# A change to a kernel

A Trainium2 kernel in Tile for eight cores. Each change is traced through the code before it is run; then its result is given, and at the end why.

## The inputs

From the reference program:

~~~python
kernel_name = 'mk_flamingo_gated_d1_seqx_r8_9386bf'
~~~

The reference program's inputs, by name, type and shape, before any split over the cores:

~~~text
x: bfloat16 [64, 64, 256]
ctx_1024: bfloat16 [64, 64, 128]
g_xattn: bfloat16 [1]
g_ffn: bfloat16 [1]
L0_xattn_Wq: bfloat16 [256, 256]
L0_xattn_bq: bfloat16 [256]
L0_xattn_Wk: bfloat16 [128, 256]
L0_xattn_bk: bfloat16 [256]
L0_xattn_Wv: bfloat16 [128, 256]
L0_xattn_bv: bfloat16 [256]
L0_xattn_Wkv_dca: bfloat16 [128, 512]
L0_xattn_bkv_dca: bfloat16 [512]
L0_xattn_qn_w: bfloat16 [16]
L0_xattn_qn_b: bfloat16 [16]
L0_xattn_kn_w: bfloat16 [16]
L0_xattn_kn_b: bfloat16 [16]
L0_xattn_kn_dca_w: bfloat16 [16]
L0_xattn_kn_dca_b: bfloat16 [16]
L0_xattn_Wo: bfloat16 [256, 256]
L0_xattn_bo: bfloat16 [256]
L0_ffn_gate_weight: bfloat16 [8, 256]
L0_ffn_w_gate: bfloat16 [8, 176, 256]
L0_ffn_w_up: bfloat16 [8, 176, 256]
L0_ffn_w_down: bfloat16 [8, 256, 176]
L0_ffn_sw_gate: bfloat16 [352, 256]
L0_ffn_sw_up: bfloat16 [352, 256]
L0_ffn_sw_down: bfloat16 [256, 352]
~~~

## The kernel

This version passes the check below. Lines that stand in the diff are not repeated here, as marked.

~~~python
import numpy as np
import ml_dtypes
from concourse import mybir
BF = mybir.dt.bfloat16
F32 = mybir.dt.float32
I32 = mybir.dt.int32
ACT = mybir.ActivationFunctionType
OP = mybir.AluOpType
AX = mybir.AxisListType
CORES = ("core_a", "core_b", "hbm")
WSZ = 880 + 512
def input_shard_spec():
    return {
        "x": (CORES, None, None),
        "ctx_1024": (CORES, None, None),
        "L0_ffn_w_gate": (CORES, None, None),
        "L0_ffn_w_up": (CORES, None, None),
        "L0_ffn_w_down": (CORES, None, None),
        "L0_ffn_sw_gate": (CORES, None),
        "L0_ffn_sw_up": (CORES, None),
        "L0_ffn_sw_down": (None, CORES),
    }
def _bf(a):
    return np.ascontiguousarray(a.astype(np.float32)).astype(ml_dtypes.bfloat16)
def _consts():
    ident = np.eye(128)
    j = np.arange(128) % 64
    ind = np.zeros((128, 128))
    ind[0] = j < 48
    ind[1] = j >= 48
    ones = np.zeros((128, 128))
    ones[0] = 1.0
    mask = np.stack([j < 48, j >= 48], 1).astype(np.float32)
    p = np.arange(128)
    tab = np.zeros((128, 10))
    tab[:, 0], tab[:, 1] = 1.0, 0.25
    for par in range(2):
        on = ((p // 16) % 2 == par).astype(np.float32)
        for i, sc in enumerate([4.0, 1.0, 4.0, 1.0]):
            tab[:, 2 + 4 * par + i] = sc * on
    pack = np.concatenate([ind, ones, mask, tab], 1)
    neg = np.zeros((2, 16, 2, 16, 2, 64))
    keys = np.arange(64)
    for ih in range(2):
        for jj in range(16):
            for w in range(2):
                neg[ih, jj, w, jj, ih, (keys >= 48) == (w == 1)] = -1.0
    return _bf(ident), _bf(pack), _bf(neg.reshape(64, 2048))
def kernel(tc, ins, outs):
    nc = tc.nc
    out = outs[0]
    x, ctx = ins["x"], ins["ctx_1024"]
    W = {k[3:]: v for k, v in ins.items() if k.startswith("L0_")}
    c_id, c_pk, c_ng = _consts()
    d_id = nc.inline_tensor(c_id, name="kident")
    d_pk = nc.inline_tensor(c_pk, name="kpack")
    d_ng = nc.inline_tensor(c_ng, name="kneg")
    cw_dram = nc.dram_tensor("cw_scratch", [2, 2048], BF)
    with (
        tc.sbuf_pool(name="wp", bufs=1) as wp,
        tc.sbuf_pool(name="ap", bufs=1) as ap,
        tc.sbuf_pool(name="sp", bufs=2) as sp,
        tc.psum_pool(name="pm", bufs=1) as pm,
    ):
        def a2():
            return pm.tile([128, 2, 512], F32, name="a2", tag="a2", bufs=3)
        def tpt():
            return pm.tile([128, 1024], BF, name="tp", tag="tp", bufs=1)
        def tpf():
            return pm.tile([128, 512], F32, name="tpf", tag="tp", bufs=1)
        def act_():
            return pm.tile([128, 1024], BF, name="ac", tag="ac", bufs=1)
        def acf():
            return pm.tile([128, 512], F32, name="acf", tag="ac", bufs=1)
        x_sb = ap.tile([128, 4, 256], BF, name="x_sb")
        xr = x[:, :, :].rearrange("(t b) s d -> (b s) t d", b=2)
        c_sb = ap.tile([128, 4, 128], BF, name="c_sb")
        identt = wp.tile([128, 128], BF, name="ident")
        ident = identt[:]
        wkv = wp.tile([128, 2, 512], BF, name="wkv")
        wq = wp.tile([128, 2, 256], BF, name="wq")
        pk = wp.tile([128, 268], BF, name="pk")
        ind, ones, maskc = pk[:, 0:128], pk[:, 128:256], pk[:, 256:258]
        nc.sync.dma_start(out=x_sb[:, 0:2, :], in_=xr[:, 0:2, :])
        nc.scalar.dma_start(out=c_sb[:], in_=ctx[:, :, :].rearrange("(t b) s d -> (b s) t d", b=2))
        nc.gpsimd.dma_start(out=identt[:], in_=d_id[:, :])
        nc.sync.dma_start(out=wkv[:, 0, 0:256], in_=W["xattn_Wk"][:, :])
        nc.scalar.dma_start(out=wkv[:, 1, :], in_=W["xattn_Wkv_dca"][:, :])
        nc.sync.dma_start(out=wkv[:, 0, 256:512], in_=W["xattn_Wv"][:, :])
# ... lines 90 to 95 stand in the diff
        nc.vector.memset(eps_hd[:], 16e-6)
        ball = wp.tile([128, 16, 3, 16], BF, name="ball")
        nc.vector.memset(ball[:], 0.0)
        bo = wp.tile([128, 256], BF, name="bo")
        nc.vector.memset(bo[:], 0.0)
        ctxm = ap.tile([128, 2, 8, 64], BF, name="ctxm")
        nc.vector.memset(ctxm[:], 0.0)
        nc.gpsimd.dma_start(out=ball[0:1, 0:8, 1:3, :], in_=W["xattn_bk"][:].rearrange("(o h t d) -> o h t d", o=1, h=8, t=2))
        nc.gpsimd.dma_start(out=ball[0:1, 8:16, 1:3, :], in_=W["xattn_bv"][:].rearrange("(o h t d) -> o h t d", o=1, h=8, t=2))
        bd = W["xattn_bkv_dca"][:].rearrange("(o t h d) -> o t h d", o=1, t=2, h=16)
        nc.gpsimd.dma_start(out=ball[1:2, :, 1, :], in_=bd[:, 0, :, :])
        nc.gpsimd.dma_start(out=ball[0:1, :, 0, :], in_=W["xattn_bq"][:].rearrange("(o h d) -> o h d", o=1, h=16))
        nc.gpsimd.dma_start(out=pk[:], in_=d_pk[:, :])
        nc.gpsimd.dma_start(out=ball[1:2, :, 2, :], in_=bd[:, 1, :, :])
        raw = wp.tile([128, 6], BF, name="raw")
# ... lines 111 to 118 stand in the diff
            nc.sync.dma_start(out=wn1[:, m, :], in_=W["ffn_" + a][0, 0:128, :])
            nc.sync.dma_start(out=wn2[0:48, m, :], in_=W["ffn_" + a][0, 128:176, :])
            nc.sync.dma_start(out=wn2[48:92, m, :], in_=W["ffn_" + b][:, :])
        wdn = wp.tile([128, 2, 220], BF, name="wdn")
        nc.sync.dma_start(out=wdn[:, :, 0:176], in_=W["ffn_w_down"][0, :, :].rearrange("(k p) f -> p k f", p=128))
        nc.sync.dma_start(out=wdn[:, :, 176:220], in_=W["ffn_sw_down"][:, :].rearrange("(k p) f -> p k f", p=128))
        gw = wp.tile([8, 256], BF, name="gw")
        nc.sync.dma_start(out=gw[:], in_=W["ffn_gate_weight"][:, :])
        wo = wp.tile([128, 2, 256], BF, name="wo")
        for c in range(2):
            nc.sync.dma_start(out=wo[64 * c:64 * c + 64, :, :], in_=W["xattn_Wo"][128 * c:128 * c + 128, :].rearrange("(k p) n -> p k n", p=64))
        negsel = wp.tile([64, 2048], BF, name="negsel")
        nc.gpsimd.dma_start(out=negsel[:], in_=d_ng[:, :])
        gb = wp.tile([128, 2], BF, name="gb")
        nc.gpsimd.dma_start(out=gb[:, 0:1], in_=ins["g_xattn"][:].partition_broadcast(128))
        nc.gpsimd.dma_start(out=gb[:, 1:2], in_=ins["g_ffn"][:].partition_broadcast(128))
        nc.gpsimd.dma_start(out=bo[0:1, :], in_=W["xattn_bo"][:].rearrange("(o n) -> o n", o=1))
        maxT = ap.tile([64, 4, 64], BF, name="maxT")
        vaug = ap.tile([128, 8, 8, 34], BF, name="vaug")
        mkf = wp.tile([128, 2], F32, name="mkf")
        nc.gpsimd.tensor_copy(out=mkf[:], in_=maskc)
        for i in range(2):
            nc.gpsimd.tensor_copy(
# ... lines 142 to 307 stand in the diff
                for bb in range(2):
                    for i in range(4):
                        b, ih, im = 2 * t + bb, i // 2, i % 2
                        nc.tensor.matmul(
# ... lines 312 to 323 stand in the diff
            for c in range(2):
                for bb in range(2):
                    for par in range(2):
                        for i in range(4):
                            b, ih, im = 2 * t + bb, i // 2, i % 2
                            nc.tensor.matmul(
# ... lines 330 to 350 stand in the diff
                c, im, par = hh // 4, (hh // 2) % 2, hh % 2
                for bb in range(2):
                    for ih in range(2):
                        nc.tensor.matmul(
                            s[64 * bb:64 * bb + 64, ih, hh * 34:hh * 34 + 34],
# ... lines 356 to 361 stand in the diff
            cn = sp.tile([128, 2, 2, 8, 16], BF, name="cn", tag="cn")
            for w in range(2):
                nc.vector.tensor_tensor(
                    out=cn[:, w, :, :, :], in0=v[:, :, :, 16 * w:16 * w + 16],
# ... lines 366 to 372 stand in the diff
                for w in range(2):
                    nc.tensor.matmul(s[:, k * 128:(k + 1) * 128], lhsT=cn[:, w, k, :, :].rearrange("p a b -> p (a b)"), rhs=ident, start=(w == 0), stop=(w == 1))
            nc.scalar.copy(out=ctxT[:, :, t * 128:(t + 1) * 128], in_=s[:, 0:256].rearrange("p (k n) -> p k n", k=2))
            nc.tensor.matmul(s[:, 256:512], lhsT=ones, rhs=bo[:], start=True, stop=False)
            for k in range(2):
                nc.tensor.matmul(s[:, 256:512], lhsT=ctxT[:, k, t * 128:(t + 1) * 128], rhs=wo[:, k, :], start=False, stop=(k == 1))
            nc.vector.scalar_tensor_tensor(out=x1[:, t, :], in0=s[:, 256:512], scalar=tg[:, 0:1], in1=x_sb[:, t, :], op0=OP.mult, op1=OP.add)
        x2T = ap.tile([128, 2, 512], BF, name="x2T")
        xlT = ap.tile([128, 2, 512], BF, name="xlT")
        cwb = ap.tile([128, 2, 8, 256], BF, name="cwb")
        def rsqrt_newton(r, v, eps):
            vh = sp.tile([128, 2], F32, name="vh", tag="vh")
            ve = sp.tile([128, 2], F32, name="ve", tag="ve")
            t = sp.tile([128, 2], F32, name="nt_", tag="nt_")
            nc.vector.tensor_scalar(out=ve[:], in0=v, scalar1=eps, scalar2=None, op0=OP.add)
            nc.vector.tensor_scalar(out=vh[:], in0=ve[:], scalar1=-0.5, scalar2=None, op0=OP.mult)
            nc.vector.tensor_scalar(out=r.bitcast(I32), in0=ve[:].bitcast(I32), scalar1=1, scalar2=None, op0=OP.arith_shift_right)
            nc.vector.tensor_scalar(out=r.bitcast(I32), in0=r.bitcast(I32), scalar1=-1, scalar2=0x5F3759DF, op0=OP.mult, op1=OP.add)
            for _ in range(3):
                nc.vector.tensor_tensor(out=t[:], in0=r, in1=r, op=OP.mult)
                nc.vector.tensor_tensor(out=t[:], in0=t[:], in1=vh[:], op=OP.mult)
# ... lines 394 to 400 stand in the diff
                last_exp.append(nc.scalar.activation(out=rs[:], in_=rs[:], func=ACT.Exp, scale=-0.5))
            else:
                rsqrt_newton(rs[:], mv[:, :, 1], 1e-5)
            ps, pl = tpt(), act_()
            for i in range(2):
                t = 2 * h + i
                xh = sp.tile([128, 256], BF, name="xh", tag="xh")
                nc.vector.tensor_scalar(out=xh[:], in0=x1[:, t, :], scalar1=mv[:, i, 0:1], scalar2=rs[:, i:i + 1], op0=OP.subtract, op1=OP.mult)
                for k in range(2):
                    nc.tensor.transpose(ps[:, k * 256 + i * 128:k * 256 + (i + 1) * 128], xh[:, k * 128:(k + 1) * 128], ident)
                xf = sp.tile([128, 256], F32, name="xf", tag="xf")
                nc.gpsimd.tensor_scalar(out=xf[:], in0=x1[:, t, :], scalar1=mv[:, i, 0:1], scalar2=rs[:, i:i + 1], op0=OP.subtract, op1=OP.mult)
                xl = sp.tile([128, 256], BF, name="xl", tag="xl")
                nc.gpsimd.tensor_tensor(out=xl[:], in0=xf[:], in1=xh[:], op=OP.subtract)
                for k in range(2):
                    nc.tensor.transpose(pl[:, k * 256 + i * 128:k * 256 + (i + 1) * 128], xl[:, k * 128:(k + 1) * 128], ident)
            nc.vector.tensor_copy(out=x2T[:, :, h * 256:(h + 1) * 256], in_=ps[:, 0:512].rearrange("p (k n) -> p k n", k=2))
            nc.scalar.copy(out=xlT[:, :, h * 256:(h + 1) * 256], in_=pl[:, 0:512].rearrange("p (k n) -> p k n", k=2))
        def route(h):
            lg = tpf()
            for i in range(2):
                t = 2 * h + i
                n = 0
                for src in (x2T, xlT):
                    for k in range(2):
                        nc.tensor.matmul(lg[:, i * 8:i * 8 + 8], lhsT=src[:, k, t * 128:(t + 1) * 128], rhs=gwT[:, k, :], start=(n == 0), stop=(n == 3))
                        n += 1
            lgv = lg[:, 0:16].rearrange("p (t e) -> p t e", e=8)
            sh = [128, 2, 8]
            m8 = sp.tile(sh, F32, name="m8", tag="m8")
            for i in range(2):
                nc.vector.max(out=m8[:, i, :], in_=lgv[:, i, :])
            ls = sp.tile(sh, F32, name="ls", tag="ls")
            nc.vector.tensor_tensor(out=ls[:], in0=lgv, in1=m8[:, :, 0:1].broadcast_to(sh), op=OP.subtract)
            mk = sp.tile(sh, F32, name="mk", tag="mk")
            nc.vector.tensor_tensor(out=mk[:], in0=lgv, in1=m8[:, :, 1:2].broadcast_to(sh), op=OP.is_ge)
            th = sp.tile(sh, F32, name="th", tag="th")
            nc.scalar.activation(out=th[:], in_=ls[:], func=ACT.Tanh, scale=0.5)
            den = sp.tile(sh, F32, name="den", tag="den")
            nc.vector.tensor_scalar(out=den[:], in0=th[:], scalar1=-1.0, scalar2=1.0, op0=OP.mult, op1=OP.add)
            nc.vector.reciprocal(out=den[:], in_=den[:])
            ee = sp.tile(sh, F32, name="ee", tag="ee")
            nc.vector.scalar_tensor_tensor(out=ee[:], in0=th[:], scalar=1.0, in1=den[:], op0=OP.add, op1=OP.mult)
            zz = sp.tile([128, 2], F32, name="zz", tag="zz")
            nc.vector.tensor_reduce(out=zz[:], in_=ee[:], axis=AX.X, op=OP.add)
            em = sp.tile(sh, F32, name="em", tag="em")
            nc.vector.tensor_tensor(out=em[:], in0=ee[:], in1=mk[:], op=OP.mult)
            z2 = sp.tile([128, 2], F32, name="z2", tag="z2")
            nc.vector.tensor_reduce(out=z2[:], in_=em[:], axis=AX.X, op=OP.add)
            nc.vector.scalar_tensor_tensor(out=z2[:], in0=zz[:], scalar=1e-20, in1=z2[:], op0=OP.mult, op1=OP.add)
            nc.vector.reciprocal(out=z2[:], in_=z2[:])
            cw = sp.tile(sh, BF, name="cw", tag="cw")
            nc.vector.tensor_tensor(out=cw[:], in0=em[:], in1=z2[:].unsqueeze(2).broadcast_to(sh), op=OP.mult)
            cwp = tpt()
            for i in range(2):
                nc.tensor.transpose(cwp[0:8, i * 128:(i + 1) * 128], cw[:, i, :], ident)
            cwT = sp.tile([8, 256], BF, name="cwT", tag="cwT")
# ... lines 458 to 471 stand in the diff
        route(0)
        ln2(1)
        route(1)
        hT = ap.tile([128, 2, 8, 2, 256], BF, name="hT")
        accs = []
        def gate_up(h, n, ps):
            e0, second = 2 * (n // 2), n % 2
            f, off = (92, 128) if second else (128, 0)
            for m in range(2):
                for j in range(2):
                    for k in range(2):
                        o = (2 * m + k) * 220 + off
                        nc.tensor.matmul(ps[0:f, m, j * 256:(j + 1) * 256], lhsT=every_w[:, e0 + j, o:o + f], rhs=x2T[:, k, h * 256:(h + 1) * 256], start=(k == 0), stop=(k == 1))
            sg = sp.tile([128, 512], BF, name="sg", tag="sg")
            nc.scalar.activation(out=sg[0:f, :], in_=ps[0:f, 0, :], func=ACT.Silu)
            nc.vector.tensor_tensor(out=hT[0:f, h, n, :, :].rearrange("p j n -> p (j n)"), in0=sg[0:f, :], in1=ps[0:f, 1, :], op=OP.mult)
        def down(h, n):
            e0, second = 2 * (n // 2), n % 2
            f, r, off = (92, 48, 1136) if second else (128, 128, 880)
            nc.vector.tensor_tensor(out=hT[0:r, h, n, :, :], in0=hT[0:r, h, n, :, :], in1=cwb[0:r, h, e0:e0 + 2, :], op=OP.mult)
            for j in range(2):
                for i in range(2):
                    nc.tensor.matmul(
                        accs[h][:, i * 256:(i + 1) * 256], lhsT=hT[0:f, h, n, j, i * 128:(i + 1) * 128],
                        rhs=every_w[0:f, e0 + j, off:off + 256], start=(n == 0 and j == 0 and i == 0),
                        stop=(n == 7 and j == 1 and i == 1), skip_group_check=True,
                    )
        mine = ap.tile([128, 4, 256], BF, name="mine")
        every = [ap.tile([128, 8, 512], BF, name=f"every{h}") for h in range(2)]
        ov = out[:, :, :].rearrange("b s d -> (b s) d").rearrange("(r h i p) d -> h p r i d", p=128, i=2, h=2)
        seq = [(h, n) for h in range(2) for n in range(8)]
        plan = {4: 1, 5: 1, 6: 1, 7: 1, 8: 2, 9: 2, 10: 2, 11: 1, 12: 1, 13: 1, 14: 1, 15: 2}
        done = 0
        with tc.collective(replica_groups=[list(range(8))], shared_outs=[e[:] for e in every], sems=2) as cc:
            recvs = cc.sems
            def finish(h):
                for i in range(2):
                    t = 2 * h + i
                    nc.vector.scalar_tensor_tensor(out=mine[:, t, :], in0=accs[h][:, i * 256:(i + 1) * 256], scalar=tg[:, 1:2], in1=x1[:, t, :], op0=OP.mult, op1=OP.add)
                cc.remote_dma_broadcast_einops(every[h][:], mine[:, 2 * h:2 * h + 2, :].rearrange("p t n -> p (t n)"), remote_sem=recvs[h], repeat="R p f -> S p R f")
                cc.wait_inc(recvs[h], 16, acquire=[every[h][:]])
                for i in range(2):
                    (nc.sync if i else nc.scalar).dma_start(out=ov[h][:, :, i, :], in_=every[h][:, :, i * 256:(i + 1) * 256])
            for s, (h, n) in enumerate(seq):
                gate_up(h, n, a2())
                for _ in range(plan.get(s, 0)):
                    dh, dn = seq[done]
                    if dn == 0:
                        accs.append(acf() if dh == 0 else tpf())
                    down(dh, dn)
                    done += 1
                    if dn == 7:
                        finish(dh)
            assert done == 15 or done == 16, done
            while done < 16:
                down(*seq[done])
                done += 1
                if done == 16:
                    finish(1)
~~~

## The check

Each version is built for the chip and then run in the instruction-level simulator with its race detector on. The run must end, and the outputs must be finite and agree with the reference within bounds. A version can fail by a data race, a semaphore race, a deadlock, NaN or inf, wrong values, a read of memory that it has not written, or a refusal by the build. The simulator fills memory that was never written with NaN and refuses most reads of bytes that still belong to an earlier tile. Tile gives a tile its slot at its first write; tiles of one tag take their slots in the order in which the code first writes them, while other ready work may be reordered; a deadlock over slots is found when the kernel is built.

## Change 1, to the kernel above

~~~diff
--- before.py
+++ after.py
@@ -90,6 +90,8 @@
         nc.scalar.dma_start(out=wq[:], in_=W["xattn_Wq"][:, :].rearrange("(k p) n -> p k n", p=128))
         nc.scalar.preload_act_table_set("natural_log_exp_and_others")
         nc.sync.dma_start(out=x_sb[:, 2:4, :], in_=xr[:, 2:4, :])
+        warm = wp.tile([128, 512], BF, name="warm")
+        nc.vector.memset(warm[:], 0.0)
         eps_ln = wp.tile([128, 1], F32, name="eps_ln")
         nc.vector.memset(eps_ln[:], 1e-5)
         eps_hd = wp.tile([128, 1], F32, name="eps_hd")
@@ -111,8 +113,6 @@
         for i, n in enumerate(["qn_w", "qn_b", "kn_w", "kn_b", "kn_dca_w", "kn_dca_b"]):
             (nc.sync if i < 3 else nc.gpsimd).dma_start(out=raw[:, i:i + 1], in_=W["xattn_" + n][:].partition_broadcast(8))
         lnc = wp.tile([128, 10], F32, name="lnc")
-        nc.vector.tensor_tensor(out=lnc[:, 0:6], in0=raw[:], in1=pk[:, 258:264], op=OP.mult)
-        nc.vector.tensor_tensor(out=lnc[:, 6:10], in0=raw[:, 2:6], in1=pk[:, 264:268], op=OP.mult)
         wn1 = wp.tile([128, 2, 256], BF, name="wn1")
         wn2 = wp.tile([92, 2, 256], BF, name="wn2")
         for m, (a, b) in enumerate([("w_gate", "sw_gate"), ("w_up", "sw_up")]):
@@ -142,166 +142,180 @@
                 out=vaug[:, :, :, 32 + i].rearrange("p b h -> p (b h)").unsqueeze(2),
                 in_=maskc[:, i:i + 1].unsqueeze(1).broadcast_to([128, 64, 1]),
             )
+        xnT = ap.tile([128, 2, 512], BF, name="xnT")
+        kblk = ap.tile([128, 2, 2, 4, 2, 64], BF, name="kblk")
+        qT = ap.tile([128, 2, 512], BF, name="qT")
+        wkc = wp.tile([128, 2, 256], BF, name="wkc")
+        wqc = wp.tile([128, 2, 256], BF, name="wqc")
+        bcs = wp.tile([128, 16, 2], F32, name="bcs")
+        bc = wp.tile([128, 16, 2, 16], BF, name="bc")
+        tg = wp.tile([128, 2], F32, name="tg")
+        mine_w = ap.tile([128, WSZ], BF, name="mine_w")
+        every_w = ap.tile([128, 8, WSZ], BF, name="every_w")
+        gwT = wp.tile([128, 2, 8], BF, name="gwT")
+        hs = {}
         def center(dst, src, n):
-            s = sp.tile([128, 32], F32, name="cs", tag="cs")
-            nc.vector.tensor_reduce(out=s[:, 0:n], in_=src, axis=AX.X, op=OP.add)
+            c = sp.tile([128, 32], F32, name="cs", tag="cs")
+            nc.vector.tensor_reduce(out=c[:, 0:n], in_=src, axis=AX.X, op=OP.add)
             nc.vector.scalar_tensor_tensor(
-                out=dst, in0=s[:, 0:n].unsqueeze(2).broadcast_to([128, n, 16]), scalar=-1.0 / 16,
+                out=dst, in0=c[:, 0:n].unsqueeze(2).broadcast_to([128, n, 16]), scalar=-1.0 / 16,
                 in1=src, op0=OP.mult, op1=OP.add,
             )
-        def ln_stats(src, h, mv):
-            for i in range(2):
-                st = sp.tile([128, 6], F32, name="st", tag="st")
-                nc.vector.bn_stats(out=st[:], in_=src[:, 2 * h + i, :])
-                nc.vector.bn_aggr(out=mv[:, i, :], in_=st[:])
-        xnT = ap.tile([128, 2, 512], BF, name="xnT")
-        def ln1(h):
+        def ln_stats1(src, t, mv):
+            st = sp.tile([128, 6], F32, name="st", tag="st")
+            nc.vector.bn_stats(out=st[:], in_=src[:, t, :])
+            nc.vector.bn_aggr(out=mv[:, t % 2, :], in_=st[:])
+        def warm_up():
+            w = pm.tile([128, 2, 512], F32, name="wps", tag="a2", bufs=3)
+            for i in range(8):
+                nc.tensor.matmul(w[:, 0, :], lhsT=warm[:, 0:128], rhs=warm[:], start=True, stop=True)
+            hs["slotA"] = w
+        def xs(h):
             mv = sp.tile([128, 2, 2], F32, name="mv", tag="mv")
-            ln_stats(x_sb, h, mv)
+            for i in range(2):
+                ln_stats1(x_sb, 2 * h + i, mv)
+            hs["mv", h] = mv
+        def xr(h):
             rs = sp.tile([128, 2], F32, name="rs", tag="rs")
-            nc.scalar.activation(out=rs[:], in_=mv[:, :, 1], func=ACT.Ln, bias=eps_ln[:])
+            nc.scalar.activation(out=rs[:], in_=hs["mv", h][:, :, 1], func=ACT.Ln, bias=eps_ln[:])
             nc.scalar.activation(out=rs[:], in_=rs[:], func=ACT.Exp, scale=-0.5)
-            ps = act_()
-            for i in range(2):
-                xn = sp.tile([128, 256], BF, name="xn", tag="xn")
-                nc.vector.tensor_scalar(out=xn[:], in0=x_sb[:, 2 * h + i, :], scalar1=mv[:, i, 0:1], scalar2=rs[:, i:i + 1], op0=OP.subtract, op1=OP.mult)
+            hs["rs", h] = rs
+        def xn(h):
+            mv, rs = hs["mv", h], hs["rs", h]
+            hs["xnp", h] = ps = act_()
+            for i in range(2):
+                t = sp.tile([128, 256], BF, name="xn", tag="xn")
+                (nc.gpsimd if h else nc.vector).tensor_scalar(out=t[:], in0=x_sb[:, 2 * h + i, :], scalar1=mv[:, i, 0:1], scalar2=rs[:, i:i + 1], op0=OP.subtract, op1=OP.mult)
                 for k in range(2):
-                    nc.tensor.transpose(ps[:, k * 256 + i * 128:k * 256 + (i + 1) * 128], xn[:, k * 128:(k + 1) * 128], ident)
-            nc.scalar.copy(out=xnT[:, :, h * 256:(h + 1) * 256], in_=ps[:, 0:512].rearrange("p (k n) -> p k n", k=2))
-        warm = wp.tile([128, 512], BF, name="warm")
-        nc.vector.memset(warm[:], 0.0)
-        wps = a2()
-        for i in range(9):
-            nc.tensor.matmul(wps[:, 0, :], lhsT=warm[:, 0:128], rhs=warm[:], start=True, stop=True)
-        ln1(0)
-        cps = tpt()
-        for t in range(4):
-            nc.tensor.transpose(cps[:, t * 128:(t + 1) * 128], c_sb[:, t, :], ident)
-        cv = cps[:, 0:512].rearrange("p (b s) -> p b s", s=64)
-        nc.scalar.copy(out=ctxm[:, 0, :, 0:48], in_=cv[:, :, 0:48])
-        nc.scalar.copy(out=ctxm[:, 1, :, 48:64], in_=cv[:, :, 48:64])
-        wkc = wp.tile([128, 2, 256], BF, name="wkc")
-        center(wkc[:, 0, :].rearrange("p (h d) -> p h d", d=16), wkv[:, 0, :].rearrange("p (h t d) -> p h t d", t=2, d=16)[:, :, 0, :], 16)
-        center(wkc[:, 1, :].rearrange("p (h d) -> p h d", d=16), wkv[:, 1, 0:256].rearrange("p (h d) -> p h d", d=16), 16)
-        bcs = wp.tile([128, 16, 2], F32, name="bcs")
-        bc = wp.tile([128, 16, 2, 16], BF, name="bc")
-        nc.vector.tensor_reduce(out=bcs[:], in_=ball[:, :, 0:2, :], axis=AX.X, op=OP.add)
-        nc.vector.scalar_tensor_tensor(
-            out=bc[:].rearrange("p h t d -> p (h t) d"), in0=bcs[:].rearrange("p h t -> p (h t)").unsqueeze(2).broadcast_to([128, 32, 16]),
-            scalar=-1.0 / 16, in1=ball[:, :, 0:2, :], op0=OP.mult, op1=OP.add,
-        )
-        wqc = wp.tile([128, 2, 256], BF, name="wqc")
-        center(wqc[:].rearrange("p k (h d) -> p (k h) d", d=16), wq[:].rearrange("p k (h d) -> p (k h) d", d=16), 32)
-        def head_norm(ps, tag):
-            sq = sp.tile([128, 512], BF, name="sq", tag="sq")
-            nc.scalar.activation(out=sq[:], in_=ps, func=ACT.Square)
-            ss = sp.tile([128, 32], F32, name="ss", tag="ss")
-            nc.vector.tensor_reduce(out=ss[:], in_=sq[:].rearrange("p (h d) -> p h d", d=16), axis=AX.X, op=OP.add)
-            rr = sp.tile([128, 32], F32, name="rr", tag="rr")
-            nc.scalar.activation(out=rr[:], in_=ss[:], func=ACT.Ln, bias=eps_hd[:])
-            nc.scalar.activation(out=rr[:], in_=rr[:], func=ACT.Exp, scale=-0.5)
-            nt = sp.tile([128, 512], BF, name="nt", tag=tag)
-            nc.vector.tensor_tensor(
-                out=nt[:].rearrange("p (h d) -> p h d", d=16), in0=ps.rearrange("p (h d) -> p h d", d=16),
-                in1=rr[:].unsqueeze(2).broadcast_to([128, 32, 16]), op=OP.mult,
+                    nc.tensor.transpose(ps[:, k * 256 + i * 128:k * 256 + (i + 1) * 128], t[:, k * 128:(k + 1) * 128], ident)
+        def xe(h):
+            nc.scalar.copy(out=xnT[:, :, h * 256:(h + 1) * 256], in_=hs["xnp", h][:, 0:512].rearrange("p (k n) -> p k n", k=2))
+        def ct():
+            hs["cps"] = cps = tpt()
+            for t in range(4):
+                nc.tensor.transpose(cps[:, t * 128:(t + 1) * 128], c_sb[:, t, :], ident)
+        def ce():
+            cv = hs["cps"][:, 0:512].rearrange("p (b s) -> p b s", s=64)
+            nc.scalar.copy(out=ctxm[:, 0, :, 0:48], in_=cv[:, :, 0:48])
+            nc.scalar.copy(out=ctxm[:, 1, :, 48:64], in_=cv[:, :, 48:64])
+        def ck():
+            center(wkc[:, 0, :].rearrange("p (h d) -> p h d", d=16), wkv[:, 0, :].rearrange("p (h t d) -> p h t d", t=2, d=16)[:, :, 0, :], 16)
+            center(wkc[:, 1, :].rearrange("p (h d) -> p h d", d=16), wkv[:, 1, 0:256].rearrange("p (h d) -> p h d", d=16), 16)
+        def cq():
+            center(wqc[:].rearrange("p k (h d) -> p (k h) d", d=16), wq[:].rearrange("p k (h d) -> p (k h) d", d=16), 32)
+        def cb():
+            nc.vector.tensor_reduce(out=bcs[:], in_=ball[:, :, 0:2, :], axis=AX.X, op=OP.add)
+            nc.vector.scalar_tensor_tensor(
+                out=bc[:].rearrange("p h t d -> p (h t) d"), in0=bcs[:].rearrange("p h t -> p (h t)").unsqueeze(2).broadcast_to([128, 32, 16]),
+                scalar=-1.0 / 16, in1=ball[:, :, 0:2, :], op0=OP.mult, op1=OP.add,
             )
-            return nt
-        kblk = ap.tile([128, 2, 2, 4, 2, 64], BF, name="kblk")
-        qT = ap.tile([128, 2, 512], BF, name="qT")
-        def k_part(h, ps, tp):
+        def lnc_cols():
+            nc.vector.tensor_tensor(out=lnc[:, 0:6], in0=raw[:], in1=pk[:, 258:264], op=OP.mult)
+            nc.vector.tensor_tensor(out=lnc[:, 6:10], in0=raw[:, 2:6], in1=pk[:, 264:268], op=OP.mult)
+        def kp(h):
+            ps = hs["k", h] = hs["slotA"][:, 0, :] if h == 0 else tpf()[:]
             for i in range(2):
                 o = ps[:, i * 256:(i + 1) * 256]
                 b0 = 4 * h + 2 * i
                 for w in range(2):
                     nc.tensor.matmul(o, lhsT=ctxm[:, w, b0:b0 + 2, :].rearrange("p b s -> p (b s)"), rhs=wkc[:, w, :], start=(w == 0), stop=False)
                 nc.tensor.matmul(o, lhsT=ind, rhs=bc[:, :, 1, :], start=False, stop=True)
-            nt = head_norm(ps, "ntk")
-            for i in range(2):
-                for c in range(2):
-                    nc.tensor.transpose(tp[:, c * 256 + i * 128:c * 256 + (i + 1) * 128], nt[:, i * 256 + c * 128:i * 256 + (c + 1) * 128], ident)
-            v = tp[:, 0:512].rearrange("p (c b s) -> p (c b) s", c=2, b=4)
-            for par in range(2):
-                o = kblk[:, h, :, :, par, :].rearrange("p c b s -> p (c b) s")
-                for w, (s0, s1) in enumerate([(0, 48), (48, 64)]):
-                    j = 2 + 4 * par + 2 * w
-                    if par:
-                        nc.scalar.activation(out=o[:, :, s0:s1], in_=v[:, :, s0:s1], func=ACT.Identity, scale=lnc[:, j:j + 1], bias=lnc[:, j + 1:j + 2])
-                    else:
-                        nc.vector.tensor_scalar(out=o[:, :, s0:s1], in0=v[:, :, s0:s1], scalar1=lnc[:, j:j + 1], scalar2=lnc[:, j + 1:j + 2], op0=OP.mult, op1=OP.add)
-        def q_part(h, ps, tp):
+        def qp(h):
+            ps = hs["q", h] = hs["slotA"][:, 1, :] if h == 0 else acf()[:]
             for i in range(2):
                 t = 2 * h + i
                 o = ps[:, i * 256:(i + 1) * 256]
                 for k in range(2):
                     nc.tensor.matmul(o, lhsT=xnT[:, k, t * 128:(t + 1) * 128], rhs=wqc[:, k, :], start=(k == 0), stop=False)
                 nc.tensor.matmul(o, lhsT=ones, rhs=bc[:, :, 0, :], start=False, stop=True)
-            nt = head_norm(ps, "ntq")
+        def sq(w, h):
+            hs["sq", w, h] = t = sp.tile([128, 512], BF, name="sq", tag="sq" + w)
+            nc.scalar.activation(out=t[:], in_=hs[w, h], func=ACT.Square)
+        def red(w, h):
+            hs["ss", w, h] = t = sp.tile([128, 32], F32, name="ss", tag="ss" + w)
+            nc.vector.tensor_reduce(out=t[:], in_=hs["sq", w, h][:].rearrange("p (h d) -> p h d", d=16), axis=AX.X, op=OP.add)
+        def rt(w, h):
+            hs["rr", w, h] = t = sp.tile([128, 32], F32, name="rr", tag="rr" + w)
+            nc.scalar.activation(out=t[:], in_=hs["ss", w, h][:], func=ACT.Ln, bias=eps_hd[:])
+            nc.scalar.activation(out=t[:], in_=t[:], func=ACT.Exp, scale=-0.5)
+        def mu(w, h):
+            hs["nt", w, h] = t = sp.tile([128, 512], BF, name="nt", tag="nt" + w)
+            nc.vector.tensor_tensor(
+                out=t[:].rearrange("p (h d) -> p h d", d=16), in0=hs[w, h].rearrange("p (h d) -> p h d", d=16),
+                in1=hs["rr", w, h][:].unsqueeze(2).broadcast_to([128, 32, 16]), op=OP.mult,
+            )
+        def tr(w, h):
+            hs["T", w, h] = tp = tpt() if w == "k" else act_()
+            nt = hs["nt", w, h]
             for i in range(2):
                 for c in range(2):
                     nc.tensor.transpose(tp[:, c * 256 + i * 128:c * 256 + (i + 1) * 128], nt[:, i * 256 + c * 128:i * 256 + (c + 1) * 128], ident)
+        def ke(h):
+            v = hs["T", "k", h][:, 0:512].rearrange("p (c b s) -> p (c b) s", c=2, b=4)
+            for par in range(2):
+                o = kblk[:, h, :, :, par, :].rearrange("p c b s -> p (c b) s")
+                for w, (s0, s1) in enumerate([(0, 48), (48, 64)]):
+                    j = 2 + 4 * par + 2 * w
+                    if par or h:
+                        nc.scalar.activation(out=o[:, :, s0:s1], in_=v[:, :, s0:s1], func=ACT.Identity, scale=lnc[:, j:j + 1], bias=lnc[:, j + 1:j + 2])
+                    else:
+                        nc.vector.tensor_scalar(out=o[:, :, s0:s1], in0=v[:, :, s0:s1], scalar1=lnc[:, j:j + 1], scalar2=lnc[:, j + 1:j + 2], op0=OP.mult, op1=OP.add)
+        def qe(h):
             nc.scalar.activation(
-                out=qT[:, :, h * 256:(h + 1) * 256], in_=tp[:, 0:512].rearrange("p (c n) -> p c n", c=2),
+                out=qT[:, :, h * 256:(h + 1) * 256], in_=hs["T", "q", h][:, 0:512].rearrange("p (c n) -> p c n", c=2),
                 func=ACT.Identity, scale=lnc[:, 0:1], bias=lnc[:, 1:2],
             )
-        def v_part(g, ps):
+        def vp(g):
+            hs["v", g] = ps = acf()
             for bl in range(4):
                 b = 4 * g + bl
-                for par in range(2):
-                    o = ps[64 * par:64 * par + 64, bl * 128:(bl + 1) * 128]
-                    vm = wkv[:, 0, :].rearrange("p (c r m t d) -> p c r m t d", c=2, r=2, t=2, d=16)[:, :, par, :, 1, :]
-                    vd = wkv[:, 1, 256:512].rearrange("p (c r m) -> p c r m", c=2, r=2)[:, :, par, :]
-                    vbi = ball[:].rearrange("p (c r m) t d -> p c r m t d", c=2, r=2)[:, :, par, :, 2, :]
+                for ih in range(2):
+                    o = ps[64 * ih:64 * ih + 64, bl * 128:(bl + 1) * 128]
+                    vm = wkv[:, 0, :].rearrange("p (c r m t d) -> p c r m t d", c=2, r=2, t=2, d=16)[:, :, ih, :, 1, :]
+                    vd = wkv[:, 1, 256:512].rearrange("p (c r m) -> p c r m", c=2, r=2)[:, :, ih, :]
+                    vbi = ball[:].rearrange("p (c r m) t d -> p c r m t d", c=2, r=2)[:, :, ih, :, 2, :]
                     nc.tensor.matmul(o, lhsT=ctxm[:, 0, b, :], rhs=vm, start=True, stop=False)
                     nc.tensor.matmul(o, lhsT=ctxm[:, 1, b, :], rhs=vd, start=False, stop=False)
                     nc.tensor.matmul(o, lhsT=ind[:, 0:64], rhs=vbi, start=False, stop=True)
+        def ve(g):
             for w in range(2):
                 nc.scalar.activation(
                     out=vaug[:, 4 * g:4 * g + 4, :, 16 * w:16 * w + 16].rearrange("p b h d -> p (b h) d"),
-                    in_=ps.rearrange("p (h d) -> p h d", d=16), func=ACT.Copy, scale=mkf[:, w:w + 1],
+                    in_=hs["v", g][:].rearrange("p (h d) -> p h d", d=16), func=ACT.Copy, scale=mkf[:, w:w + 1],
                 )
-        fa = a2()
-        k_part(0, fa[:, 0, :], tpt())
-        q_part(0, fa[:, 1, :], act_())
-        sa = a2()
-        v_part(0, sa[:, 0, :])
-        v_part(1, sa[:, 1, :])
-        ln1(1)
-        sb = a2()
-        k_part(1, sb[:, 0, :], tpt())
-        q_part(1, sb[:, 1, :], act_())
-        mine_w = ap.tile([128, WSZ], BF, name="mine_w")
-        every_w = ap.tile([128, 8, WSZ], BF, name="every_w")
-        tp = tpt()
-        for m in range(2):
+        def wt():
+            nc.gpsimd.memset(mine_w[64:128, 1136:1392], 0.0)
+            tp = act_()
+            for m in range(2):
+                for k in range(2):
+                    o = (2 * m + k) * 220
+                    nc.tensor.transpose(tp[:, o:o + 128], wn1[:, m, k * 128:(k + 1) * 128], ident)
+                    nc.tensor.transpose(tp[:, o + 128:o + 220], wn2[:, m, k * 128:(k + 1) * 128], ident[0:92, 0:92])
+            nc.scalar.copy(out=mine_w[:, 0:880], in_=tp[:, 0:880])
+            tp = tpt()
             for k in range(2):
-                o = (2 * m + k) * 220
-                nc.tensor.transpose(tp[:, o:o + 128], wn1[:, m, k * 128:(k + 1) * 128], ident)
-                nc.tensor.transpose(tp[:, o + 128:o + 220], wn2[:, m, k * 128:(k + 1) * 128], ident[0:92, 0:92])
-        nc.scalar.copy(out=mine_w[:, 0:880], in_=tp[:, 0:880])
-        tp = act_()
-        for k in range(2):
-            nc.tensor.transpose(tp[:, k * 128:(k + 1) * 128], wdn[:, k, 0:128], ident)
-            nc.tensor.transpose(tp[0:92, 256 + k * 128:256 + (k + 1) * 128], wdn[:, k, 128:220], ident)
-        for k in range(2):
-            nc.tensor.transpose(tp[:, 512 + k * 8:512 + k * 8 + 8], gw[:, k * 128:(k + 1) * 128], ident[0:8, 0:8])
-        nc.vector.memset(mine_w[64:128, 1136:1392], 0.0)
-        nc.vector.tensor_copy(out=mine_w[:, 880:1136], in_=tp[:, 0:256])
-        nc.vector.tensor_copy(out=mine_w[0:92, 1136:1392], in_=tp[0:92, 256:512])
-        gwT = wp.tile([128, 2, 8], BF, name="gwT")
-        nc.vector.tensor_copy(out=gwT[:], in_=tp[:, 512:528].rearrange("p (k e) -> p k e", k=2))
-        with tc.collective(replica_groups=[list(range(8))], shared_outs=[every_w[:]], sems=1) as cc:
-            (recv,) = cc.sems
-            cc.remote_dma_broadcast_einops(every_w[:], mine_w[:], remote_sem=recv, repeat="R p f -> S p R f")
-            cc.wait_inc(recv, 16, acquire=[every_w[:]])
-        tg = wp.tile([128, 2], F32, name="tg")
-        nc.scalar.activation(out=tg[:], in_=gb[:], func=ACT.Exp, scale=2.0)
-        nc.vector.tensor_scalar(out=tg[:], in0=tg[:], scalar1=1.0, scalar2=None, op0=OP.add)
-        nc.vector.reciprocal(out=tg[:], in_=tg[:])
-        nc.vector.tensor_scalar(out=tg[:], in0=tg[:], scalar1=-2.0, scalar2=1.0, op0=OP.mult, op1=OP.add)
+                nc.tensor.transpose(tp[:, k * 128:(k + 1) * 128], wdn[:, k, 0:128], ident)
+                nc.tensor.transpose(tp[0:92, 256 + k * 128:256 + (k + 1) * 128], wdn[:, k, 128:220], ident)
+            for k in range(2):
+                nc.tensor.transpose(tp[:, 512 + k * 8:512 + k * 8 + 8], gw[:, k * 128:(k + 1) * 128], ident[0:8, 0:8])
+            nc.scalar.copy(out=mine_w[:, 880:1136], in_=tp[:, 0:256])
+            nc.scalar.copy(out=mine_w[0:92, 1136:1392], in_=tp[0:92, 256:512])
+            nc.scalar.copy(out=gwT[:], in_=tp[:, 512:528].rearrange("p (k e) -> p k e", k=2))
+            with tc.collective(replica_groups=[list(range(8))], shared_outs=[every_w[:]], sems=1) as cc:
+                (recv,) = cc.sems
+                cc.remote_dma_broadcast_einops(every_w[:], mine_w[:], remote_sem=recv, repeat="R p f -> S p R f")
+                cc.wait_inc(recv, 16, acquire=[every_w[:]])
+        def tgu():
+            nc.scalar.activation(out=tg[:], in_=gb[:], func=ACT.Exp, scale=2.0)
+            nc.vector.tensor_scalar(out=tg[:], in0=tg[:], scalar1=1.0, scalar2=None, op0=OP.add)
+            nc.vector.reciprocal(out=tg[:], in_=tg[:])
+            nc.vector.tensor_scalar(out=tg[:], in0=tg[:], scalar1=-2.0, scalar2=1.0, op0=OP.mult, op1=OP.add)
         ctxT = ap.tile([128, 2, 512], BF, name="ctxT")
         last_exp = []
         x1 = ap.tile([128, 4, 256], F32, name="x1")
-        def scores(t, st):
+        sts = [dict() for _ in range(4)]
+        def S(t):
+            st = sts[t]
             h = t // 2
             s = a2()
             for c in range(2):
@@ -312,12 +326,17 @@
                             s[64 * ih:64 * ih + 64, im, c * 256 + bb * 128:c * 256 + bb * 128 + 128], lhsT=qT[32 * i:32 * i + 32, c, b * 64:(b + 1) * 64],
                             rhs=kblk[32 * i:32 * i + 32, h, c, b % 4, :, :].rearrange("p i s -> p (i s)"), start=True, stop=True,
                         )
+            st["s"] = s
+        def M(t):
+            st = sts[t]
+            s = st["s"]
             mx = sp.tile([128, 16, 2], BF, name="mx", tag="mx")
             s3 = s[:].rearrange("p c (h s) -> p (c h) s", s=64)
             nc.vector.tensor_reduce(out=mx[:, :, 0], in_=s3[:, :, 0:48], axis=AX.X, op=OP.max)
             nc.vector.tensor_reduce(out=mx[:, :, 1], in_=s3[:, :, 48:64], axis=AX.X, op=OP.max)
             st["mx"] = mx
-        def probs(t, st):
+        def P(t):
+            st = sts[t]
             h = t // 2
             s = a2()
             sv = s[:].rearrange("p m (c r b q) -> p m c r b q", c=2, r=2, b=2)
@@ -330,21 +349,31 @@
                                 sv[64 * ih:64 * ih + 64, im, c, par, bb, :], lhsT=kblk[32 * i:32 * i + 32, h, c, b % 4, par, :],
                                 rhs=qT[32 * i:32 * i + 32, c, b * 64:(b + 1) * 64], start=(c + bb + par == 0), stop=False, skip_group_check=True,
                             )
+            st["sT"] = s
+        def MT(t):
+            st = sts[t]
             tp = tpt()
             nc.tensor.transpose(tp[0:32, 0:128], st["mx"][:].rearrange("p h w -> p (h w)"), ident)
             for ih in range(2):
                 nc.vector.tensor_copy(out=maxT[32 * ih:32 * ih + 32, t, :], in_=tp[0:32, 64 * ih:64 * ih + 64])
+            s = st["sT"]
+            sv = s[:].rearrange("p m (c r b q) -> p m c r b q", c=2, r=2, b=2)
             for j in range(16):
                 im, c, bb, par = j // 8, (j // 4) % 2, (j // 2) % 2, j % 2
                 nc.tensor.matmul(
                     sv[:, im, c, par, bb, :], lhsT=negsel[:, j * 128:(j + 1) * 128],
                     rhs=maxT[:, t, :], start=False, stop=(j % 8 == 7), skip_group_check=True,
                 )
+            st["sT"] = s
+        def E(t):
+            st = sts[t]
+            s = st["sT"]
             pT = sp.tile([128, 2, 2, 2, 2, 64], BF, name="pT", tag="pT")
             for m in range(2):
                 last_exp.append(nc.scalar.activation(out=pT[:, m, :, :, :, :].rearrange("p c r b q -> p (c r b q)"), in_=s[:, m, :], func=ACT.Exp))
             st["p"] = pT
-        def pv(t, st):
+        def V(t):
+            st = sts[t]
             pT = st["p"]
             s = a2()
             for hh in range(8):
@@ -356,6 +385,10 @@
                             lhsT=pT[64 * ih:64 * ih + 64, im, c, par, bb, :],
                             rhs=vaug[64 * ih:64 * ih + 64, 2 * t + bb, hh, :], start=True, stop=True,
                         )
+            st["v"] = s
+        def N(t):
+            st = sts[t]
+            s = st["v"]
             v = s[:, :, 0:272].rearrange("p r (h n) -> p r h n", n=34)
             rc = sp.tile([128, 2, 8, 2], F32, name="rc", tag="rc")
             nc.vector.reciprocal(out=rc[:], in_=v[:, :, :, 32:34])
@@ -366,7 +399,8 @@
                     in1=rc[:, :, :, w:w + 1].broadcast_to([128, 2, 8, 16]), op=OP.mult,
                 )
             st["cn"] = cn
-        def oproj(t, st):
+        def O(t):
+            st = sts[t]
             cn = st["cn"]
             s = acf()
             for k in range(2):
@@ -394,7 +428,8 @@
                 nc.vector.scalar_tensor_tensor(out=r, in0=t[:], scalar=1.5, in1=r, op0=OP.add, op1=OP.mult)
         def ln2(h):
             mv = sp.tile([128, 2, 2], F32, name="mv2", tag="mv2")
-            ln_stats(x1, h, mv)
+            for i in range(2):
+                ln_stats1(x1, 2 * h + i, mv)
             rs = sp.tile([128, 2], F32, name="rs2", tag="rs2")
             if h == 0:
                 nc.scalar.activation(out=rs[:], in_=mv[:, :, 1], func=ACT.Ln, bias=eps_ln[:])
@@ -458,14 +493,15 @@
             nc.vector.tensor_copy(out=cwT[:], in_=cwp[0:8, 0:256])
             nc.sync.dma_start(out=cw_dram[h, :].rearrange("(e n) -> e n", e=8), in_=cwT[:])
             nc.sync.dma_start(out=cwb[:, h, :, :].rearrange("p e n -> p (e n)"), in_=cw_dram[h, :].partition_broadcast(128))
-        sts = [dict() for _ in range(4)]
-        S, P, V, O = scores, probs, pv, oproj
-        order = [(S, 0), (S, 1), (P, 0), (S, 2), (P, 1), (V, 0), (S, 3), (V, 1), (O, 0), (P, 2), (O, 1), (P, 3), (ln2, 0), (V, 2), (V, 3), (O, 2), (O, 3)]
-        for fn, t in order:
-            if fn is ln2:
-                ln2(t)
-            else:
-                fn(t, sts[t])
+        with tc.manual_schedule(engines={mybir.EngineType.PE, mybir.EngineType.Activation, mybir.EngineType.DVE}):
+            warm_up()
+            xs(0); xr(0); ct(); xn(0); ce(); ck(); xe(0); kp(0); cb(); cq(); sq("k", 0); qp(0)
+            red("k", 0); sq("q", 0); lnc_cols(); rt("k", 0); red("q", 0); mu("k", 0); rt("q", 0); tr("k", 0); ke(0)
+            mu("q", 0); tr("q", 0); xs(1); qe(0)
+            S(0); xr(1); S(1); kp(1); M(0); sq("k", 1); xn(1); P(0); xe(1); qp(1); red("k", 1); MT(0); sq("q", 1); rt("k", 1); M(1)
+            E(0); mu("k", 1); tr("k", 1); P(1); MT(1); red("q", 1); ke(1); rt("q", 1); E(1); vp(0); mu("q", 1); ve(0); tr("q", 1); V(0); qe(1)
+            N(0); S(2); tgu(); V(1); vp(1); N(1); ve(1); S(3); O(0); M(2); P(2); O(1); wt(); MT(2); M(3); E(2)
+            P(3); MT(3); E(3); ln2(0); V(2); N(2); V(3); N(3); O(2); O(3)
         pre = nc.scalar.preload_act_table_set("silu_and_others")
         for e in last_exp:
             tc.add_manual_dep(pre.ins, e.ins.name, mybir.DependencyInfo(mybir.DependencyClass.NoSync, mybir.DependencyReason.DATA), reason="table")
~~~

### Trace

1. Hunks in order.
   - Lines 90 to 95: the `warm` tile and its DVE memset move earlier.
   - Lines 111 to 118: the two `lnc` products go from here into `lnc_cols()`.
   - Main hunk: straight-line code becomes small functions that pass tiles through `hs`. `kp(1)` now uses `tpf()` (tag `tp`), `qp(1)` and `vp(g)` use `acf()` (tag `ac`), and `kp(0)` and `qp(0)` use the two banks of the warm-up tile. The `mine_w` memset goes to gpsimd, as does `xn(1)`; `ke(1)` goes wholly to ACT; the evacuations in `wt()` go to ACT. The sp tags become `sqk/sqq`, `ssk/ssq`, `rrk/rrq`, `ntk/ntq`.
   - Attention hunks: `scores/probs/pv/oproj` split into S, M, P, MT, E, V, N, O, with state in `sts`.
   - `ln2`: the statistics come from `ln_stats1`.
   - Last hunk: the `order` list becomes a call sequence inside `tc.manual_schedule` over PE, Activation and DVE.

2. `warm` and `lnc`. The memset of all 512 columns precedes `warm_up()`. `lnc_cols()` is called before `ke(0)` and `qe(0)`, the first readers of `lnc`, and it writes columns 0:6 and 6:10, all ten. Closed by `sq("q", 0); lnc_cols(); rt("k", 0)`.

3. Names. Does `def xr(h)` break the input view `xr`? The last use of the view is `in_=xr[:, 2:4, :]`, which runs before the `def`. The new `ve` function is hidden inside `rsqrt_newton` by that function's own tile `ve`. The keys `hs["k", h]` and `hs[w, h]` are the same tuples. No fault here.

4. Moved engines. `xn(1)` on gpsimd takes `x_sb`, `mv` and `rs`, all SBUF, and writes an SBUF bf16 tile. The Trainium skill's PSUM page bars GpSimd from PSUM, and no operand is there. The gpsimd memset of `mine_w[64:128, 1136:1392]` precedes the ACT copy to rows 0:92 in code, and the overlap on rows 64 to 91 is a write-after-write that Tile tracks. For `ke(1)`, ACT reads PSUM `tp` and writes SBUF `kblk`. All are legal.

5. Bank budget: `a2` has 3 slots of 2 banks, `tp` 1 bank, `ac` 1 bank, 8 in total. With `bufs=1`, each new `tp` tile waits at its first write until every accessor of the previous one is done. Whether that wait can be met now depends on the fixed order of PE, ACT and DVE, so each tag needs a walk.

6. Tag `a2`. #1 is the warm-up tile, last read by `mu("q",0)`. #2 S(0), #3 S(1), then #4 P(0) in #1's slot: `mu("q", 0)` stands before P(0). #5 P(1) takes S(0)'s slot, after M(0). #6 V(0) takes S(1)'s, after M(1). #7 S(2) takes P(0)'s, after E(0). #8 V(1) takes P(1)'s, after E(1). #9 S(3) takes V(0)'s, after N(0). #10 P(2) takes V(1)'s, after N(1). #11 P(3) takes S(2)'s, after M(2). Every releasing read precedes the claim in code. No cycle.

7. Tag `ac`. The tiles are xn(0), tr(q,0), xn(1), qp(1), vp(0), tr(q,1), vp(1), O(0), and so on. One claim precedes its release: `vp(0); mu("q", 1); ve(0)`. The first matmul of vp(0) waits for `mu("q",1)` on DVE. That instruction needs `rt("q",1)` on ACT and `red("q",1)` on DVE. Does anything ahead of it on DVE or ACT need vp(0)? The DVE work before it is MT(1)'s copies and `red("q",1)`; the ACT work is `ke(1)`, `rt("q",1)` and E(1). None reads vp(0). PE merely waits, so this claim is satisfiable.

8. Tag `tp`. The tiles are #1 ct, read last by ce; #2 tr(k,0), read last by ke(0); #3 `kp(1)` through `tpf()[:]`; #4 MT(0) through `tp = tpt()`; #5 tr(k,1); #6 MT(1). Tiles #1 and #2 are released in code before their successors. Who reads #3? `sq("k",1)` reads `hs["k",1]`, and `red` reads only the SBUF copy `sq`. But `mu("k",1)` has `in0=hs[w, h].rearrange(...)`, so it reads PSUM tile #3 again.

9. The order around it is `red("k", 1); MT(0); sq("q", 1); rt("k", 1); M(1)`, and on the next line `E(0); mu("k", 1); tr("k", 1)`. So #4 is claimed by the first instruction of MT(0), `nc.tensor.transpose(tp[0:32, 0:128], st["mx"]...)`, before the last read of #3. Can `mu("k",1)` run first, as `mu("q",1)` could in step 7?
   - MT(0) also holds two DVE instructions, `nc.vector.tensor_copy(out=maxT[32 * ih:32 * ih + 32, t, :], in_=tp[0:32, ...])`, which read what the transpose writes into #4.
   - DVE is among the engines of `manual_schedule`. Its stream there is red(k,1), two maxT copies, M(1)'s two reductions, `mu("k",1)`.
   - The transpose needs #3 released, hence `mu("k",1)` complete.
   - `mu("k",1)` stands behind the maxT copies on DVE.
   - The maxT copies need the transpose.
   
   This is a closed cycle over one slot: transpose (PE), copy (DVE), mu (DVE), back to the transpose.

10. Could something break it? A second `tp` slot would, but `tpt()` and `tpf()` both say `tag="tp", bufs=1`. Reordering DVE would, but the block names DVE as manually scheduled, and the Trainium skill gives VectorE a strict FIFO queue. A different home for `hs["k",1]` would, but the expression is `hs["slotA"][:, 0, :] if h == 0 else tpf()[:]`, and h is 1. A second path exists too: E(0) on ACT needs the negsel matmuls of MT(0), though it is not needed for the cycle. The h = 0 pass escapes because kp(0) lives in `slotA`.

11. Remaining `tp` claims, briefly. MT(1) claims #6 before `ke(1)` reads #5. `ke(1)` is all ACT through `if par or h`, and its ACT predecessors, up to E(0), need MT(0) but not MT(1). That one is satisfiable if step 9 is set aside. `wt()` takes `act_()` after O(1)'s acf, and `tpt()` before MT(2)'s; its reads are ACT copies inside `wt`. No further cycle.

12. Weighing. The operand changes and names hold. The slot cycle at MT(0) rests on program order and a single buffer, not on timing, so it holds on every schedule and is met while the slots are assigned, before values or races can matter. The forecast is a deadlock over the `tp` slot, reported when the kernel is built.

Verdict before the run: it deadlocks (chance of passing: 4 in 100).

### Result

The version deadlocked.

~~~text
concourse.bass_interp.DeadlockException: Deadlock detected!
Tile tp_395 (needed by I-396, InstMatmult from kernel.py::356) is waiting for a slot of tag 'tp' (without tag= or offset=, a tile's tag is its name) of pool 'pm' (bufs=1); all of that tag's slots are held by tpf_331.
If the tiles on a line above must be live at the same time, raise bufs= for their tag or give some of them another tag.
Core 0, ins I-397, InstTensorCopy from kernel.py::358 deadlocked waiting for instruction I-396, InstMatmult from kernel.py::356 to complete in instruction I-397
Core 0, ins I-398, InstTensorCopy from kernel.py::358 deadlocked waiting for instruction I-396, InstMatmult from kernel.py::356 to complete in instruction I-398
Core 0, ins I-398, InstTensorCopy from kernel.py::358 deadlocked waiting for instruction I-397, InstTensorCopy from kernel.py::358 to start in instruction I-398
Core 0, ins I-399, InstMatmult from kernel.py::363 deadlocked waiting for instruction I-398, InstTensorCopy from kernel.py::358 to complete in instruction I-399
Core 0, ins I-399, InstMatmult from kernel.py::363 deadlocked waiting for instruction I-397, InstTensorCopy from kernel.py::358 to complete in instruction I-399
Core 0, ins I-399, InstMatmult from kernel.py::363 deadlocked waiting for instruction I-396, InstMatmult from kernel.py::356 to start in instruction I-399
Core 0, ins I-400, InstMatmult from kernel.py::363 deadlocked waiting for instruction I-399, InstMatmult from kernel.py::363 to start in instruction I-400
Core 0, ins I-401, InstMatmult from kernel.py::363 deadlocked waiting for instruction I-398, InstTensorCopy from 
~~~

## Trying a fix

Steps 8 and 9 of the trace found this fault. `tp_395` is the tile of MT(0), `tpf_331` that of `kp(1)`; I-396 is the transpose, and I-397 and I-398 are the `maxT` copies standing ahead of `mu("k", 1)`. The message is cut within I-401.

~~~diff
--- before.py
+++ after.py
@@ -499,6 +499,6 @@
             red("k", 0); sq("q", 0); lnc_cols(); rt("k", 0); red("q", 0); mu("k", 0); rt("q", 0); tr("k", 0); ke(0)
             mu("q", 0); tr("q", 0); xs(1); qe(0)
-            S(0); xr(1); S(1); kp(1); M(0); sq("k", 1); xn(1); P(0); xe(1); qp(1); red("k", 1); MT(0); sq("q", 1); rt("k", 1); M(1)
-            E(0); mu("k", 1); tr("k", 1); P(1); MT(1); red("q", 1); ke(1); rt("q", 1); E(1); vp(0); mu("q", 1); ve(0); tr("q", 1); V(0); qe(1)
+            S(0); xr(1); S(1); kp(1); M(0); sq("k", 1); xn(1); P(0); xe(1); qp(1); red("k", 1); rt("k", 1); mu("k", 1); MT(0); sq("q", 1); M(1)
+            E(0); tr("k", 1); P(1); MT(1); red("q", 1); ke(1); rt("q", 1); E(1); vp(0); mu("q", 1); ve(0); tr("q", 1); V(0); qe(1)
             N(0); S(2); tgu(); V(1); vp(1); N(1); ve(1); S(3); O(0); M(2); P(2); O(1); wt(); MT(2); M(3); E(2)
             P(3); MT(3); E(3); ln2(0); V(2); N(2); V(3); N(3); O(2); O(3)
~~~

`mu("k", 1)` now needs only `rt("k", 1)`, `red("k", 1)` and `sq("k", 1)`, none of which needs MT(0), so the `kp(1)` tile is released before the transpose claims its slot. MT(1) still waits for the later `ke(1)`, and `vp(0)` for `mu("q", 1)`; neither reader needs the waiting PE work. No tile or bank is added. The remaining risk is a race or a wrong value that the deadlock hid. Chance of passing: 87 in 100.

The patched version read memory that it had not written, or went out of bounds.

~~~text
concourse.bass_interp.WorkerFailure: Worker process crashed during simulation: 2 (exit code 1), 3 (exit code 1), 4 (exit code 1), 5 (exit code 1), 6 (exit code 1), 7 (exit code 1), 8 (exit code 1)
Worker 2 raised RuntimeError: Attempt to read data for sbuf tensor bc_181 (id: 36) accessed memory that's uninitialized
(The other workers' errors are in this exception's `raised`, and on stderr.)
~~~

### A second try, on top of the first

The first fault is gone: the build passed and the simulation began; another fault that the deadlock hid now shows. Worker 2 reports a read of `bc_181` before any write. The only writer of `bc` is the `scalar_tensor_tensor` in `cb()`. `kp(0)` reads `bc[:, :, 1, :]` as the bias operand of its third matmul, yet change 1 wrote `kp(0); cb(); cq()`. A read traced ahead of the write has no dependency on it. Before change 1, `bc` was computed ahead of `k_part(0, ...)`. The repair has to put `cb()` before `kp(0)`; swapping the two calls does so and leaves each engine's own order as it was. `qp(0)` already follows `cb()` and `cq()`, and the later printed calls follow the calls that write their operands.

~~~diff
--- before.py
+++ after.py
@@ -496,5 +496,5 @@
         with tc.manual_schedule(engines={mybir.EngineType.PE, mybir.EngineType.Activation, mybir.EngineType.DVE}):
             warm_up()
-            xs(0); xr(0); ct(); xn(0); ce(); ck(); xe(0); kp(0); cb(); cq(); sq("k", 0); qp(0)
+            xs(0); xr(0); ct(); xn(0); ce(); ck(); xe(0); cb(); kp(0); cq(); sq("k", 0); qp(0)
             red("k", 0); sq("q", 0); lnc_cols(); rt("k", 0); red("q", 0); mu("k", 0); rt("q", 0); tr("k", 0); ke(0)
             mu("q", 0); tr("q", 0); xs(1); qe(0)
~~~

`cb()` writes all of `bc` from `ball` and `bcs`, so the matmul in `kp(0)` gains a dependency on a complete write. `cb()` holds only two DVE instructions and `kp(0)` only PE matmuls, so the DVE order stays `ck`, `cb`, `cq` and no slot claim moves. `cb()` needs nothing from `kp(0)`, so no cycle arises. What remains is a race or a wrong value past the point where the simulation stopped. Chance of passing: 90 in 100.

The patched version passed the check.

The run confirms that the two reorderings together clear the deadlock and the unwritten read; the patched version was not run on a chip. The patch cures both faults and keeps the split into stages. In the new order `sq("q", 1)` queues on ACT behind `rt("k", 1)`, and the transpose and copies of `MT(0)` come after `mu("k", 1)`.

## Why change 1 failed

A single-buffer tag frees its slot only after the last access; the pool code gives that one slot. Before the change, the second k projection lay in an `a2` tile, and no manual order held the engines.

The second fault has its own rule: a read gets its dependency from writes that stand earlier in the code.

On a chip. The build stops while the instructions are being ordered, so no program exists and nothing reaches a chip.

The trace in hindsight. The forecast was right. Step 9 decided it, and steps 8 and 10 supplied the late read by `mu` and the single slot.

Step 12 is false in "The operand changes and names hold": the failing order runs `kp(0); cb();`, so `kp(0)` reads `bc` before it is written. The trace missed it, and the first try's run showed it once the deadlock was gone.

Step 7's list before `mu("q",1)`, "MT(1)'s copies and `red("q",1)`", leaves out `red("k",1)`, the copies of `MT(0)`, `M(1)` and `mu("k",1)`, and its ACT list names `E(1)`, which stands behind `rt("q",1)`, but not `E(0)`; none of these reads `vp(0)`, so its conclusion stands.

Step 10 is false in "A second path exists too": `E(0)` does wait for `MT(0)`, but `mu("k",1)` needs only `rt("k",1)` from ACT, which stands before `E(0)`, so nothing leads from `E(0)` back to the slot. Step 1 counts `ntk/ntq` among the changed tags, but `head_norm` already used those two.

The patched version keeps the claims that steps 6, 7 and 11 call satisfiable, `vp(0)` before `mu("q", 1)` and `MT(1)` before `ke(1)` among them, and its pass agrees with those steps.

To carry over. When straight-line code is split into stages under a fixed engine order, list for each slot of a tag the claim and the last access of each tile. Check that the last access does not depend on the next claim of that slot, either through its operands or through the instructions queued ahead of it on its engine; a single buffer makes every next tile of the tag such a claim. Check also that each read comes after the write it needs in the order in which the calls run.
